# Replacing dynamic namespaces with explicit classes and named attributes for semaphores, resident tensors and kernel arguments

A Trainium2 kernel in raw Bass, reviewed for correctness before it was run.

## The reference

~~~python
import numpy as np
import jax
import jax.numpy as jnp
def _softmax(x, axis=-1):
    return jax.nn.softmax(x, axis=axis)
def _gelu(x):
    return jax.nn.gelu(x, approximate=True)
def _silu(x):
    return jax.nn.silu(x)
def _sigmoid(x):
    return jax.nn.sigmoid(x)
def _layernorm(x, axis=-1, eps=1e-05):
    m = jnp.mean(x, axis=axis, keepdims=True)
    v = jnp.var(x, axis=axis, keepdims=True)
    return (x - m) / jnp.sqrt(v + eps)
def _scatter_add(tgt, idx, src, axis=0):
    return tgt.at[idx].add(src)
def _segment_sum(src, seg, n):
    return jax.ops.segment_sum(src, seg, n)
kernel_name = 'mk_hybrid_d1_jaxref_r4_739cc8'
def setup_inputs(seed: int=0):
    np.random.seed(seed)
    _w = jnp.asarray
    def _L0_attn_a_setup():
        import jax, jax.numpy as jnp
        import numpy as np
        B, T, C, NF = (8, 512, 256, 64)
        EPS = 1e-06
        def mmnorm(x):
            return x / (jnp.max(jnp.abs(x), axis=-1, keepdims=True) + EPS)
        def _scanner(y, x, freq_W, freq_b, out_W, out_b):
            z = jnp.concatenate([y, x], axis=-1)
            f = z @ freq_W + freq_b
            z = jnp.concatenate([jnp.sin(f), jnp.cos(f)], -1) @ out_W + out_b
            return mmnorm(z)
        key = jax.random.key(seed)
        ks = jax.random.split(key, 8)
        def w(k, shape, fan_in):
            return jax.random.normal(k, shape, jnp.float32) * (1.0 / np.sqrt(fan_in))
        return {'x': jax.random.normal(ks[0], (B, T, C), jnp.float32), 'attn_W': w(ks[1], (C, 2 * C), C), 'attn_b': jnp.zeros((2 * C,), jnp.float32), 'freq_W': w(ks[2], (2 * C, NF), 2 * C), 'freq_b': jnp.zeros((NF,), jnp.float32), 'out_W': w(ks[3], (2 * NF, C), 2 * NF), 'out_b': jnp.zeros((C,), jnp.float32), 'proj_W': w(ks[4], (C, C), C), 'proj_b': jnp.zeros((C,), jnp.float32), 'identity': jax.random.uniform(ks[5], (C,), jnp.float32)}
    _L0_attn_a_in = _L0_attn_a_setup()
    def _L0_attn_b_setup():
        import jax, jax.numpy as jnp
        import numpy as np
        HID = 256
        HEADS = 16
        FEAT = 16
        HD = HID // HEADS
        EPS = 1e-05
        LN_EPS = 1e-05
        B, T = (1, 256)
        IU, JU = np.triu_indices(FEAT, 1)
        def _feature_map(x, gamma, beta):
            mu = x.mean(axis=-1, keepdims=True)
            var = ((x - mu) ** 2).mean(axis=-1, keepdims=True)
            xn = (x - mu) / jnp.sqrt(var + LN_EPS) * gamma + beta
            diag = xn * xn
            off = xn[..., IU] * xn[..., JU]
            return jnp.concatenate([diag * FEAT ** (-0.5), off * (2.0 / FEAT) ** 0.5], axis=-1)
        key = jax.random.key(seed)
        ks = jax.random.split(key, 5)
        s = 0.02
        return {'hidden_states': jax.random.normal(ks[0], (B, T, HID), dtype=jnp.float32), 'Wq': jax.random.normal(ks[1], (FEAT * HEADS, HID), dtype=jnp.float32) * s, 'Wk': jax.random.normal(ks[2], (FEAT * HEADS, HID), dtype=jnp.float32) * s, 'Wv': jax.random.normal(ks[3], (HEADS * HD, HID), dtype=jnp.float32) * s, 'Wo': jax.random.normal(ks[4], (HID, HEADS * HD), dtype=jnp.float32) * s, 'gamma': jnp.ones((FEAT,), dtype=jnp.float32), 'beta': jnp.zeros((FEAT,), dtype=jnp.float32)}
    _L0_attn_b_in = _L0_attn_b_setup()
    def _L0_ffn_setup():
        import jax, jax.numpy as jnp
        import numpy as np
        B, T, D = (2, 512, 256)
        DCD = 1024
        RET = 128
        NEXP = 1024
        NKEYS = 64
        H = 4
        KPH = 8
        key = jax.random.key(seed)
        ks = jax.random.split(key, 10)
        s = lambda k, shape, scale: jax.random.normal(k, shape, jnp.float32) * scale
        return {'hidden_states': jax.random.normal(ks[0], (B, T, D), jnp.float32), 'Wg': s(ks[1], (D, DCD), 0.02), 'bg': jnp.zeros((DCD,), jnp.float32), 'Wu': s(ks[2], (D, DCD), 0.02), 'bu': jnp.zeros((DCD,), jnp.float32), 'Wd': s(ks[3], (DCD, D), 0.02), 'bd': jnp.zeros((D,), jnp.float32), 'Wq': s(ks[4], (D, RET * H), 0.02), 'keys': s(ks[5], (H, NKEYS, 2, RET // 2), 0.02), 'down_embed': s(ks[6], (NEXP, D), 0.02), 'up_embed': s(ks[7], (NEXP, D), 0.02)}
    _L0_ffn_in = _L0_ffn_setup()
    _d = {'L0_attn_a_x': _L0_attn_a_in['x'], 'L0_attn_a_attn_W': _L0_attn_a_in['attn_W'], 'L0_attn_a_attn_b': _L0_attn_a_in['attn_b'], 'L0_attn_a_freq_W': _L0_attn_a_in['freq_W'], 'L0_attn_a_freq_b': _L0_attn_a_in['freq_b'], 'L0_attn_a_out_W': _L0_attn_a_in['out_W'], 'L0_attn_a_out_b': _L0_attn_a_in['out_b'], 'L0_attn_a_proj_W': _L0_attn_a_in['proj_W'], 'L0_attn_a_proj_b': _L0_attn_a_in['proj_b'], 'L0_attn_a_identity': _L0_attn_a_in['identity'], 'L0_attn_b_Wq': _L0_attn_b_in['Wq'], 'L0_attn_b_Wk': _L0_attn_b_in['Wk'], 'L0_attn_b_Wv': _L0_attn_b_in['Wv'], 'L0_attn_b_Wo': _L0_attn_b_in['Wo'], 'L0_attn_b_gamma': _L0_attn_b_in['gamma'], 'L0_attn_b_beta': _L0_attn_b_in['beta'], 'L0_ffn_Wg': _L0_ffn_in['Wg'], 'L0_ffn_bg': _L0_ffn_in['bg'], 'L0_ffn_Wu': _L0_ffn_in['Wu'], 'L0_ffn_bu': _L0_ffn_in['bu'], 'L0_ffn_Wd': _L0_ffn_in['Wd'], 'L0_ffn_bd': _L0_ffn_in['bd'], 'L0_ffn_Wq': _L0_ffn_in['Wq'], 'L0_ffn_keys': _L0_ffn_in['keys'], 'L0_ffn_down_embed': _L0_ffn_in['down_embed'], 'L0_ffn_up_embed': _L0_ffn_in['up_embed']}
    _x0 = _d['L0_attn_a_x']
    _d['L0_attn_a_x'] = jax.random.normal(jax.random.fold_in(jax.random.key(seed), 1), (8, 512, 256), dtype=_x0.dtype)
    del _x0
    return _d
def reference(L0_attn_a_x, L0_attn_a_attn_W, L0_attn_a_attn_b, L0_attn_a_freq_W, L0_attn_a_freq_b, L0_attn_a_out_W, L0_attn_a_out_b, L0_attn_a_proj_W, L0_attn_a_proj_b, L0_attn_a_identity, L0_attn_b_Wq, L0_attn_b_Wk, L0_attn_b_Wv, L0_attn_b_Wo, L0_attn_b_gamma, L0_attn_b_beta, L0_ffn_Wg, L0_ffn_bg, L0_ffn_Wu, L0_ffn_bu, L0_ffn_Wd, L0_ffn_bd, L0_ffn_Wq, L0_ffn_keys, L0_ffn_down_embed, L0_ffn_up_embed):
    def _L0_attn_a_ref(x, attn_W, attn_b, freq_W, freq_b, out_W, out_b, proj_W, proj_b, identity):
        import jax, jax.numpy as jnp
        import numpy as np
        B, T, C, NF = (8, 512, 256, 64)
        EPS = 1e-06
        def mmnorm(x):
            return x / (jnp.max(jnp.abs(x), axis=-1, keepdims=True) + EPS)
        def _scanner(y, x, freq_W, freq_b, out_W, out_b):
            z = jnp.concatenate([y, x], axis=-1)
            f = z @ freq_W + freq_b
            z = jnp.concatenate([jnp.sin(f), jnp.cos(f)], -1) @ out_W + out_b
            return mmnorm(z)
        b, t, c = x.shape
        qv = x @ attn_W + attn_b
        q, v = (qv[..., :c], qv[..., c:])
        n = 1
        while n < t:
            prev = jnp.concatenate([jnp.broadcast_to(identity, (b, n, c)), q[:, :t - n]], axis=1)
            q = _scanner(prev, q, freq_W, freq_b, out_W, out_b)
            n *= 2
        Y = q * v
        return Y @ proj_W + proj_b
    def _L0_attn_b_ref(hidden_states, Wq, Wk, Wv, Wo, gamma, beta):
        import jax, jax.numpy as jnp
        import numpy as np
        HID = 256
        HEADS = 16
        FEAT = 16
        HD = HID // HEADS
        EPS = 1e-05
        LN_EPS = 1e-05
        B, T = (1, 256)
        IU, JU = np.triu_indices(FEAT, 1)
        def _feature_map(x, gamma, beta):
            mu = x.mean(axis=-1, keepdims=True)
            var = ((x - mu) ** 2).mean(axis=-1, keepdims=True)
            xn = (x - mu) / jnp.sqrt(var + LN_EPS) * gamma + beta
            diag = xn * xn
            off = xn[..., IU] * xn[..., JU]
            return jnp.concatenate([diag * FEAT ** (-0.5), off * (2.0 / FEAT) ** 0.5], axis=-1)
        b, t, _ = hidden_states.shape
        q = (hidden_states @ Wq.T).reshape(b, t, HEADS, FEAT).transpose(0, 2, 1, 3)
        k = (hidden_states @ Wk.T).reshape(b, t, HEADS, FEAT).transpose(0, 2, 1, 3)
        v = (hidden_states @ Wv.T).reshape(b, t, HEADS, HD).transpose(0, 2, 1, 3)
        phi_q = _feature_map(q, gamma, beta)
        phi_k = _feature_map(k, gamma, beta)
        kv_cum = jnp.cumsum(phi_k[..., :, None] * v[..., None, :], axis=2)
        num = jnp.einsum('bhtf,bhtfd->bhtd', phi_q, kv_cum)
        den = jnp.einsum('bhtf,bhtf->bht', phi_q, jnp.cumsum(phi_k, axis=2))[..., None] + EPS
        y = (num / den).transpose(0, 2, 1, 3).reshape(b, t, HEADS * HD)
        return y @ Wo.T
    def _L0_ffn_ref(hidden_states, Wg, bg, Wu, bu, Wd, bd, Wq, keys, down_embed, up_embed):
        import jax, jax.numpy as jnp
        import numpy as np
        B, T, D = (2, 512, 256)
        DCD = 1024
        RET = 128
        NEXP = 1024
        NKEYS = 64
        H = 4
        KPH = 8
        b, t, d = hidden_states.shape
        q = (hidden_states @ Wq).reshape(b, t, 2, H, RET // 2)
        sim = jnp.einsum('btphn,hkpn->pbthk', q, keys)
        sc, ix = jax.lax.top_k(sim, KPH)
        sx, sy = (sc[0], sc[1])
        ixx, ixy = (ix[0], ix[1])
        all_sc = (sx[..., :, None] + sy[..., None, :]).reshape(b, t, H, KPH * KPH)
        all_ix = (ixx[..., :, None] * NKEYS + ixy[..., None, :]).reshape(b, t, H, KPH * KPH)
        scores, pk = jax.lax.top_k(all_sc, KPH)
        idx = jnp.take_along_axis(all_ix, pk, axis=-1)
        de = down_embed[idx]
        ue = up_embed[idx]
        w = jnp.einsum('btd,bthkd->bthk', hidden_states, de)
        w = jax.nn.silu(w) * jax.nn.softmax(scores, axis=-1)
        experts_states = jnp.einsum('bthk,bthkd->btd', w, ue)
        mlp = jax.nn.silu(hidden_states @ Wg + bg) * (hidden_states @ Wu + bu) @ Wd + bd
        return mlp + experts_states
    x = L0_attn_a_x
    x = x + _L0_attn_a_ref(_layernorm(x, axis=-1), L0_attn_a_attn_W, L0_attn_a_attn_b, L0_attn_a_freq_W, L0_attn_a_freq_b, L0_attn_a_out_W, L0_attn_a_out_b, L0_attn_a_proj_W, L0_attn_a_proj_b, L0_attn_a_identity)
    x = x + _L0_ffn_ref(_layernorm(x, axis=-1), L0_ffn_Wg, L0_ffn_bg, L0_ffn_Wu, L0_ffn_bu, L0_ffn_Wd, L0_ffn_bd, L0_ffn_Wq, L0_ffn_keys, L0_ffn_down_embed, L0_ffn_up_embed)
    x = x + _L0_attn_b_ref(_layernorm(x, axis=-1), L0_attn_b_Wq, L0_attn_b_Wk, L0_attn_b_Wv, L0_attn_b_Wo, L0_attn_b_gamma, L0_attn_b_beta)
    x = x + _L0_ffn_ref(_layernorm(x, axis=-1), L0_ffn_Wg, L0_ffn_bg, L0_ffn_Wu, L0_ffn_bu, L0_ffn_Wd, L0_ffn_bd, L0_ffn_Wq, L0_ffn_keys, L0_ffn_down_embed, L0_ffn_up_embed)
    return x
_drawn_inputs = setup_inputs
def setup_inputs(seed=0):
    import zlib
    import numpy as np
    out = dict(_drawn_inputs(seed))
    spreads = {'L0_attn_a_attn_b': (0.0, 0.1),
     'L0_attn_a_freq_b': (0.0, 0.1),
     'L0_attn_a_out_b': (0.0, 0.1),
     'L0_attn_a_proj_b': (0.0, 0.1),
     'L0_attn_b_gamma': (1.0, 0.6),
     'L0_attn_b_beta': (0.0, 0.8),
     'L0_ffn_bg': (0.0, 0.377),
     'L0_ffn_bu': (0.0, 0.374),
     'L0_ffn_bd': (0.0, 0.1)}
    factors = {'L0_attn_b_Wq': 4.85,
     'L0_attn_b_Wk': 4.751,
     'L0_attn_b_Wo': 2.706,
     'L0_ffn_Wq': 8.0,
     'L0_ffn_keys': 8.0,
     'L0_ffn_down_embed': 3.108,
     'L0_ffn_up_embed': 2.984}
    for name, (base, spread) in spreads.items():
        noise = np.random.default_rng([zlib.crc32(name.encode()), seed]).standard_normal(out[name].shape)
        drawn = base * np.exp(spread * noise) if base else spread * noise
        out[name] = jnp.asarray(drawn.astype(out[name].dtype))
    for name, factor in factors.items():
        out[name] = (out[name] * factor).astype(out[name].dtype)
    return out
~~~

## The kernel before

This version passed the check below.

Parts that the change does not touch are left out, as marked.

~~~python
from contextlib import ExitStack
from types import SimpleNamespace
import math
import concourse.bass as bass
from concourse import mybir
F32 = mybir.dt.float32
F32R = mybir.dt.float32r
BF16 = mybir.dt.bfloat16
U32 = mybir.dt.uint32
ACT = mybir.ActivationFunctionType
ALU = mybir.AluOpType
AX = mybir.AxisListType
P = 128
B, T, C = 8, 512, 256
KC = C // P
TJ = T // P
NF = 64
SHIFTS = [1 << s for s in range(9)]
TURN = 2.0 * math.pi
SIN_SCALE = 6.2831850
MAGIC = 1.5 * 2.0 ** 23
DCD, NEXP, H, NKEYS, KPH = 1024, 1024, 4, 64, 8
FC = DCD // P
NHI = NEXP // NKEYS
HEADS, FEAT = 16, 16
LN_EPS = 1e-5
BIAS = {}
_at = 0
for _name, _n in (("v", C), ("gq", P), ("z", C), ("gz", P), ("proj", C), ("bd", C), ("f", P), ("id", P)):
    BIAS[_name] = (_at, _at + _n)
    _at += _n
NBIAS = _at
START = 1
SCAN_SIGNALS = (
    "stats_ready mv_ready var_eps rstd_ready xn_ready xT_psum xT_ready z_psum v_ready gs_ready f_psum "
    "whole_ready turns_ready wave_ready peak_ready peak_eps scale_ready y_ready y_psum proj_psum x_added "
).split()
FFN_SIGNALS = (
    "stats_ready mv_ready var_eps rstd_ready xn_ready hT_psum hT_ready sim_psum sim_ready gu_psum "
    "gate_ready mid_ready w_psum reach_ready rank_step below_ready expo_ready total_ready ln_ready "
    "digits_ready turned_psum turned_ready ds_psum E_ready masked pool_sum mix_ready mix_used over_psum "
    "x_added mix_step "
).split()
ATTN_SIGNALS = (
    "stats_ready mv_ready var_eps rstd_ready xn_ready hT_psum hT_ready qkv_psum qk_ready v_ready "
    "feat_step squared var_ready rms_step rms_ready qk_normal hi_ready lo_ready turned_psum turned_ready "
    "score_psum U_ready U_masked y_psum den_step y_ready yT_psum proj_psum x_added "
).split()
def spread(ap, axis, n):
    out = ap.unsqueeze(axis)
    shape = list(out.shape)
    shape[axis] = n
    return out.to_broadcast(shape)
def setup(nc, w, io, sem):
    with ExitStack() as ctx:
        def tmp(name, shape, dt=F32):
            return ctx.enter_context(nc.sbuf_tensor(name, shape, dt))
        bank = [ctx.enter_context(nc.psum_tensor(f"setup_bank{i}", [P, 512], F32)) for i in range(4)]
        loaded = sem("loaded")
        ident_ready = sem("ident_ready")
        job_done, job_out = sem("job_done"), sem("job_out")
        bias_made, bias_moved = sem("bias_made"), sem("bias_moved")
        outw = tmp("outw", [P, C])
        freqw = tmp("freqw", [P, 4, NF])
        attnw = tmp("attnw", [P, KC, 2 * C])
        outwT = tmp("outwT", [P, KC, P])
        attnqT = tmp("attnqT", [P, KC, C])
        bq_col, bo_col, id_col = tmp("bq_col", [P, KC]), tmp("bo_col", [P, KC]), tmp("id_col", [P, KC])
        ffq = tmp("ffq", [P, KC, H, 2, NKEYS])
        ffqT = tmp("ffqT", [P, H, C])
        keys = tmp("keys_rows", [P, 2, P])
        keysT = tmp("keysT", [P, 2, P])
        de = tmp("de_rows", [P, FC, C])
        wrow = tmp("wrow", [P, 4, 2, C])
        brow = tmp("brow", [1, NBIAS])
        rest = tmp("rest", [1, NBIAS])
        parts = tmp("parts", [1, 3, NBIAS], BF16)
        fq_row = tmp("fq_row", [1, NF])
        loads = [
            (outw[:], io.out_W), (freqw[:], io.freq_W.rearrange("(k p) n -> p k n", p=P)),
            (attnw[:], io.attn_W.rearrange("(k p) n -> p k n", p=P)),
            (bq_col[:], io.attn_b[0:C].rearrange("(k p) -> p k", p=P)),
            (bo_col[:], io.out_b.rearrange("(k p) -> p k", p=P)),
            (id_col[:], io.identity.rearrange("(k p) -> p k", p=P)),
            (brow[0:1, BIAS["v"][0]:BIAS["v"][1]], io.attn_b[C:2 * C].unsqueeze(0)),
            (brow[0:1, BIAS["z"][0]:BIAS["z"][1]], io.out_b.unsqueeze(0)),
            (brow[0:1, BIAS["proj"][0]:BIAS["proj"][1]], io.proj_b.unsqueeze(0)),
            (brow[0:1, BIAS["bd"][0]:BIAS["bd"][1]], io.bd.unsqueeze(0)),
            (fq_row[:], io.freq_b.unsqueeze(0)),
            (w.wz[:], io.out_W), (w.wproj[:], io.proj_W.rearrange("(k p) n -> p k n", p=P)),
            (w.wv[:], io.attn_W[:, C:2 * C].rearrange("(k p) n -> p k n", p=P)),
            (keys[:], io.keys.rearrange("(a b) k q n -> (b k) a (q n)", a=2)),
            (de[:], io.down_embed.rearrange("(e p) c -> p e c", p=P)),
# ... lines 94 to 147 left out
        with nc.Block() as block:
            @block.sync
            def _(sp):
# ... lines 151 to 157 left out
                sp.wait_ge(bias_made, 1)
                sp.dma_start(w.bias3[:], parts[:]).then_inc(bias_moved, 16)
                sp.wait_ge(bias_moved, 16)
            @block.gpsimd
            def _(pool):
                steps = sem("pool_steps")
                pool.memset(w.ident[:], 0.0).then_inc(steps, 1)
                pool.memset(w.tri[:], 1.0).then_inc(steps, 1)
                pool.memset(w.ones3[:], 1.0)
                pool.memset(w.ones3b[:], 1.0)
                pool.memset(w.minus_half[:], -0.5)
                pool.memset(w.eps[:], LN_EPS)
                pool.memset(w.sel[:], 0.0).then_inc(steps, 1)
                pool.memset(w.selovf[:], 0.0).then_inc(steps, 1)
                pool.iota(w.iota_lo[:], pattern=[[1, NKEYS], [0, KPH]], base=0, channel_multiplier=0,
                          allow_small_or_imprecise_dtypes=True)
# ... lines 174 to 197 left out
            def _(pe):
                pe.wait_ge(loaded, 16 * len(loads))
                pe.wait_ge(ident_ready, 1)
                for n, (products, m, dst, scale) in enumerate(jobs):
# ... lines 202 to 205 left out
                    if products[0][1] is None:
                        pe.transpose(out, products[0][0], w.ident[:]).then_inc(job_done, 1)
                        turned_last = n
                        continue
# ... lines 210 to 244 left out
def scan_attention(nc, w, sem):
    with ExitStack() as ctx:
        def tmp(name, shape, dt=F32):
            return [ctx.enter_context(nc.sbuf_tensor(f"{name}{lane}", shape, dt)) for lane in range(2)]
        def psum(name, n):
            return [ctx.enter_context(nc.psum_tensor(f"{name}{lane}", [P, n], F32)) for lane in range(2)]
# ... lines 251 to 259 left out
        S = w.scan_signals
        NS = len(SHIFTS)
        ROUNDS = B // 2
# ... lines 263 to 266 left out
        with nc.Block() as block:
            @block.vector
            def _(dve):
                for b in range(B):
                    dve.wait_ge(w.x_loaded[b], 16)
                with dve.Fori(0, ROUNDS) as i:
                    for l in range(2):
                        for j in range(TJ):
                            dve.bn_stats(stats[l][:, j, :], w.x[:, bass.ds(i * 2 * TJ + l * TJ + j, 1), :]
                                         ).then_inc(S.stats_ready, 1)
                        dve.wait_ge(S.stats_ready, i * (2 * TJ) + (l + 1) * TJ + START)
                        dve.memset(pause[l][:], 0.0)
                        for j in range(TJ):
                            dve.bn_aggr(mv[l][:, j, :], stats[l][:, j, :]).then_inc(S.mv_ready, 1)
                    for l in range(2):
                        dve.wait_ge(S.rstd_ready, nth(i, 1, 0, l) + START)
                        for j in range(TJ):
                            dve.tensor_scalar(xn[l][:, j, :], w.x[:, bass.ds(i * 2 * TJ + l * TJ + j, 1), :],
                                              mv[l][:, j, 0:1], rstd[l][:, j:j + 1],
                                              ALU.subtract, ALU.mult).then_inc(S.xn_ready, 1)
                    for l in range(2):
                        dve.wait_ge(S.z_psum, nth(i, NS + 1, 0, l) + START)
                        dve.tensor_copy(gs[l][:], twice(gb[l])).then_inc(S.gs_ready, 1)
                    for s in range(NS):
                        for l in range(2):
                            dve.wait_ge(S.whole_ready, nth(i, NS, s, l) + START)
                            dve.scalar_tensor_tensor(out=turns[l][:], in0=whole[l][:], scalar=MAGIC, in1=fb[l][:],
                                                     op0=ALU.subtract, op1=ALU.subtract).then_inc(S.turns_ready, 1)
                        for l in range(2):
                            dve.wait_ge(S.z_psum, nth(i, NS + 1, s + 1, l) + START)
                            dve.tensor_reduce(peak[l][:], zb[l][:].rearrange("p (j c) -> p j c", c=C), AX.X, ALU.max,
                                              apply_absolute_value=True).then_inc(S.peak_ready, 1)
                            dve.wait_ge(S.peak_ready, nth(i, NS, s, l) + START)
                            dve.tensor_scalar(peak[l][:], peak[l][:], 1e-6, None, ALU.add).then_inc(S.peak_eps, 1)
                            dve.wait_ge(S.peak_eps, nth(i, NS, s, l) + START)
                            dve.reciprocal(scale[l][:], peak[l][:]).then_inc(S.scale_ready, 1)
                            dve.wait_ge(S.scale_ready, nth(i, NS, s, l) + START)
                            if s < NS - 1:
                                for j in range(TJ):
                                    g = dve.tensor_scalar(gs[l][:, 2 * j:2 * j + 2], twice(gb[l])[:, 2 * j:2 * j + 2],
                                                          scale[l][:, j:j + 1], None, ALU.mult)
                                g.then_inc(S.gs_ready, 1)
                            else:
                                dve.wait_ge(S.v_ready, nth(i, 1, 0, l) + START)
                                for j in range(TJ):
                                    dve.scalar_tensor_tensor(out=xn[l][:, j, :], in0=zb[l][:, j * C:(j + 1) * C],
                                                             scalar=scale[l][:, j:j + 1], in1=v[l][:, j, :],
                                                             op0=ALU.mult, op1=ALU.mult).then_inc(S.y_ready, 1)
                    for l in range(2):
                        dve.wait_ge(S.proj_psum, nth(i, 1, 0, l) + START)
                        xs = w.x[:, bass.ds((i * 2 + l) * TJ, TJ), :].rearrange("p j c -> p (j c)")
                        dve.tensor_tensor(xs, zb[l][:], xs, ALU.add).then_inc(S.x_added, 1)
            @block.gpsimd
            def _(pool):
# ... lines 321 to 409 left out
def experts_ffn(nc, w, sem, tag):
    with ExitStack() as ctx:
        def tmp(name, shape, dt=F32):
            return ctx.enter_context(nc.sbuf_tensor(f"{tag}_{name}", shape, dt))
        def psum(name, n):
            return ctx.enter_context(nc.psum_tensor(f"{tag}_{name}", [P, n], F32))
        G = TJ * H
        R = NHI + NKEYS
# ... lines 418 to 445 left out
        E = tmp("E", [P, 2, H, T])
        S = w.ffn_signals[tag]
        ROUNDS = B
        RANK_STEPS = 26
        MIX2 = 2 * TJ + FC + 1
        with nc.Block() as block:
# ... lines 452 to 598 left out
            def _(pe):
                with pe.Fori(0, ROUNDS) as i:
# ... lines 601 to 659 left out
                    for c in range(FC):
                        if c >= 2:
                            experts(c - 2)
                        for h in range(H):
# ... lines 664 to 668 left out
                            pe.matmul(bk[4 + n % 2], w.sel[:, c].rearrange("r a e -> r (a e)"), scoreT[0:R, h, :],
                                      start=True, stop=True).then_inc(S.ds_psum, 1)
                    experts(FC - 2)
                    experts(FC - 1)
            @block.scalar
            def _(act):
                with act.Fori(0, ROUNDS) as i:
                    act.wait_ge(S.hT_psum, i + 1 + START)
                    act.wait_ge(S.w_psum, i * FC + START)
                    act.activation(hT[:].rearrange("p k t -> p (k t)"), bk01[:], ACT.Copy).then_inc(S.hT_ready, 1)
                    act.wait_ge(S.ds_psum, i * (FC * H) + START)
                    for t in range(TJ):
                        act.wait_ge(S.sim_psum, i * TJ + t + 1 + START)
                        act.activation(sim_row[:, t * 512:(t + 1) * 512], bk[2 + t % 2], ACT.Copy).then_inc(S.sim_ready, 1)
                    def gates(f):
                        act.wait_ge(S.gu_psum, i * FC + f + 1 + START)
                        if f >= 2:
                            act.wait_ge(S.mid_ready, i * FC + f - 1 + START)
                        act.activation(gate[:, f % 2, :], bk[4] if f % 2 == 0 else bk[0], ACT.Silu,
                                       bias=w.bg[:, f:f + 1]).then_inc(S.gate_ready, 1)
                    for f in range(TJ):
                        gates(f)
                    act.wait_ge(S.below_ready, i + 1 + START)
                    act.activation(expo[:], below[:], ACT.Exp).then_inc(S.expo_ready, 1)
                    act.wait_ge(S.total_ready, i + 1 + START)
                    act.activation(ln_total[:], total[:], ACT.Ln).then_inc(S.ln_ready, 1)
                    for f in range(TJ, FC):
                        gates(f)
                    act.wait_ge(S.mix_ready, i * FC + START)
                    for c in range(FC):
                        act.wait_ge(S.w_psum, i * FC + c + 1 + START)
                        act.activation(reach[:, c, :], bk[(4, 5, 0, 1)[c % 4]], ACT.Silu).then_inc(S.reach_ready, 1)
                    for h in range(H):
                        rows = R + 1 if h == 0 else R
                        act.wait_ge(S.turned_psum, i * H + h + 1 + START)
                        act.activation(scoreT[0:rows, h, :], bk[2 + h % 2][0:rows, :], ACT.Copy).then_inc(S.turned_ready, 1)
                        act.activation(digitsT[:, h, :], bk[h % 2].bitcast(BF16)[0:R, 0:T], ACT.Copy
                                       ).then_inc(S.turned_ready, 1)
                    for c in range(FC):
                        if c >= 2:
                            act.wait_ge(S.mix_used, i * FC + c - 1 + START)
                        for h in range(H):
                            n = c * H + h
                            act.wait_ge(S.ds_psum, i * (FC * H) + n + 1 + START)
                            act.activation(E[:, c % 2, h], bk[4 + n % 2], ACT.Exp).then_inc(S.E_ready, 1)
def linear_attention(nc, w, sem):
    with ExitStack() as ctx:
        def tmp(name, shape, dt=F32):
            return ctx.enter_context(nc.sbuf_tensor(f"b_{name}", shape, dt))
        def psum(name, n):
            return ctx.enter_context(nc.psum_tensor(f"b_{name}", [P, n], F32))
        COL = [0, 640, 1024, 512]
        NCOL = 1280
        NG = 2 * HEADS
        HP = HEADS // 2
        QH = 4
# ... lines 725 to 740 left out
        U = tmp("U", [P, 2, NCOL])
        den, inv = tmp("den", [P, TJ, QH]), tmp("inv", [P, TJ, QH])
        S = w.attn_signals
        consts = sem("b_consts")
        STEPS = 5
# ... lines 746 to 750 left out
        with nc.Block() as block:
            @block.vector
            def _(dve):
                dve.memset(va[:], 1.0).then_inc(consts, 1)
                dve.memset(eps16[:], LN_EPS * FEAT).then_inc(consts, 1)
                dve.memset(half[:], -0.5).then_inc(consts, 1)
                dve.tensor_scalar(w.gamma[:], w.gamma[:], math.sqrt(FEAT), None, ALU.mult).then_inc(consts, 1)
                dve.wait_ge(consts, 4)
                with dve.Fori(0, B) as i:
                    for j in range(TJ):
                        dve.bn_stats(stats[:, j, :], w.x[:, bass.ds(i * TJ + j, 1), :]).then_inc(S.stats_ready, 1)
                    dve.wait_ge(S.stats_ready, i * TJ + TJ + START)
                    dve.memset(pause[:], 0.0)
                    for j in range(TJ):
                        dve.bn_aggr(mv[:, j, :], stats[:, j, :]).then_inc(S.mv_ready, 1)
                    dve.wait_ge(S.rstd_ready, i + 1 + START)
                    for j in range(TJ):
                        dve.tensor_scalar(xn[:, j, :], w.x[:, bass.ds(i * TJ + j, 1), :], mv[:, j, 0:1],
                                          rstd[:, j:j + 1], ALU.subtract, ALU.mult).then_inc(S.xn_ready, 1)
                    for t in range(TJ):
                        dve.wait_ge(S.qkv_psum, i * TJ + t + 1 + START)
                        dve.wait_ge(S.qk_ready, i * TJ + t + 1 + START)
                        dve.tensor_copy(va[:, t, :, 0:FEAT],
                                        score[t % 2][:, 512:512 + C].rearrange("p (h f) -> p h f", f=FEAT)
                                        ).then_inc(S.v_ready, 1)
                    dve.wait_ge(S.qk_ready, i * TJ + TJ + START)
                    dve.tensor_reduce(sums[:], qk[:], AX.X, ALU.add).then_inc(S.feat_step, 1)
                    dve.wait_ge(S.feat_step, i * STEPS + 1 + START)
                    dve.scalar_tensor_tensor(out=qk[:], in0=spread(sums[:], 2, FEAT), scalar=-1.0 / FEAT, in1=qk[:],
                                             op0=ALU.mult, op1=ALU.add).then_inc(S.feat_step, 1)
                    dve.wait_ge(S.squared, i + 1 + START)
                    dve.tensor_reduce(rms[:], squares, AX.X, ALU.add).then_inc(S.var_ready, 1)
                    dve.wait_ge(S.rms_ready, i + 1 + START)
                    dve.tensor_tensor(qk[:], qk[:], spread(rms[:], 2, FEAT), ALU.mult).then_inc(S.feat_step, 1)
                    dve.wait_ge(S.feat_step, i * STEPS + 3 + START)
                    dve.tensor_tensor(qk[:], qk[:], spread(w.gamma[:], 1, TJ * NG), ALU.mult).then_inc(S.feat_step, 1)
                    dve.wait_ge(S.feat_step, i * STEPS + 4 + START)
                    dve.tensor_tensor(qk[:], qk[:], spread(w.beta[:], 1, TJ * NG), ALU.add).then_inc(S.feat_step, 1)
                    dve.wait_ge(S.hi_ready, i * (2 * TJ) + 2 * TJ + START)
                    heads = qk[:].rearrange("p (t m h) f -> p t m h f", m=2, h=HEADS)
                    for m, (hi, lo) in enumerate((((0, 1), (2, 3)), ((0, 2), (1, 3)))):
                        for t in range(TJ):
                            part = stacked[m][:, t]
                            for s in lo:
                                one = dve.tensor_tensor(part[:, :, s, :], heads[:, t, m], part[:, :, 0, :],
                                                        ALU.subtract)
                            one.then_inc(S.lo_ready, 1)
                    for u in range(1, 2 * HP, 2):
                        dve.wait_ge(S.turned_psum, i * (2 * HP) + u + 1 + START)
                        dve.tensor_copy(qkT[u % 2][:, u // 2, :], bank_of(u)).then_inc(S.turned_ready, 1)
                    for n in range(HEADS // QH):
                        dve.wait_ge(S.y_psum, i * HEADS + QH * (n + 1) + START)
                        y = yb[n % 2][:, 0:TJ * QH * V1].rearrange("p (t h f) -> p t h f", t=TJ, f=V1)
                        dve.tensor_scalar(den[:], y[:, :, :, FEAT], 1e-5, None, ALU.add).then_inc(S.den_step, 1)
                        dve.wait_ge(S.den_step, i * (2 * HEADS // QH) + 2 * n + 1 + START)
                        dve.reciprocal(inv[:], den[:]).then_inc(S.den_step, 1)
                        dve.wait_ge(S.den_step, i * (2 * HEADS // QH) + 2 * n + 2 + START)
                        out = xn[:].rearrange("p t (h f) -> p t h f", f=FEAT)[:, :, QH * n:QH * (n + 1), :]
                        dve.tensor_tensor(out, y[:, :, :, 0:FEAT], spread(inv[:], 3, FEAT), ALU.mult
                                          ).then_inc(S.y_ready, 1)
                    dve.wait_ge(S.proj_psum, i + 1 + START)
                    xs = w.x[:, bass.ds(i * TJ, TJ), :].rearrange("p j c -> p (j c)")
                    dve.tensor_tensor(xs, score[1][:, 0:TJ * C], xs, ALU.add).then_inc(S.x_added, 1)
            @block.gpsimd
            def _(pool):
                pool.wait_ge(consts, 4)
                with pool.Fori(0, B) as i:
                    pool.wait_ge(S.xn_ready, i * TJ + START)
                    pool.wait_ge(S.mv_ready, i * TJ + TJ + START)
                    pool.tensor_tensor(rstd[:], mv[:, :, 1], w.eps[:, 0:TJ], ALU.add).then_inc(S.var_eps, 1)
                    pool.wait_ge(S.var_eps, i + 1 + START)
                    pool.tensor_tensor(rstd[:], rstd[:], w.minus_half[:, 0:TJ], ALU.pow).then_inc(S.rstd_ready, 1)
                    pool.wait_ge(S.var_ready, i + 1 + START)
                    pool.tensor_tensor(rms[:], rms[:], eps16[:], ALU.add).then_inc(S.rms_step, 1)
                    pool.wait_ge(S.rms_step, i + 1 + START)
                    pool.tensor_tensor(rms[:], rms[:], half[:], ALU.pow).then_inc(S.rms_ready, 1)
                    for h in range(HEADS):
                        pool.wait_ge(S.U_ready, i * HEADS + h + 1 + START)
                        for at in COL:
                            diagonal = U[:, h % 2, at:at + P]
                            last = pool.tensor_tensor(diagonal, diagonal, w.tri[:], ALU.mult)
                        last.then_inc(S.U_masked, 1)
            @block.tensor
            def _(pe):
# ... lines 835 to 840 left out
                with pe.Fori(0, B) as i:
                    pe.wait_ge(S.xn_ready, i * TJ + TJ + START)
                    turn(xn, score[0]).then_inc(S.hT_psum, 1)
                    pe.wait_ge(S.hT_ready, i * 2 + 1 + START)
                    pe.wait_ge(S.x_added, i + START)
                    for t in range(TJ):
                        if t >= 2:
                            pe.wait_ge(S.v_ready, i * TJ + t - 1 + START)
                        for out, weights in ((score[t % 2][:, 0:512], w.wqk), (score[t % 2][:, 512:512 + C], w.wvb)):
                            for k in range(KC):
                                mm = pe.matmul(out, hT[:, k, t * P:(t + 1) * P], weights[:, k, :],
                                               start=(k == 0), stop=(k == KC - 1))
                        mm.then_inc(S.qkv_psum, 1)
                    pe.wait_ge(S.v_ready, i * TJ + TJ + START)
                    for u in range(2 * HP):
                        m, hp = u % 2, u // 2
                        if u == 0:
                            pe.wait_ge(S.lo_ready, i * (2 * TJ) + 2 * TJ + START)
                        if u >= 6:
                            pe.wait_ge(S.turned_ready if m else S.qk_normal, i * HP + (u - 6) // 2 + 1 + START)
                        for t in range(TJ):
                            mm = pe.transpose(bank_of(u)[:, t * P:(t + 1) * P],
                                              stacked[m][:, t, 2 * hp:2 * hp + 2].rearrange("p h s f -> p (h s f)"),
                                              w.ident[:])
                        mm.then_inc(S.turned_psum, 1)
                    def scores(h):
                        rows = slice(64 * (h % 2), 64 * (h % 2) + 64)
                        if h == 0:
                            pe.wait_ge(S.turned_ready, i * HP + HP + START)
                            pe.wait_ge(S.qk_normal, i * HP + HP + START)
                        if h >= 2:
                            pe.wait_ge(S.U_ready, i * HEADS + h - 1 + START)
                        for n, kb in enumerate((0, 3, 1, 2)):
                            mm = pe.matmul(score[h % 2][:, COL[kb]:COL[kb] + T - kb * P],
                                           qkT[1][rows, h // 2, kb * P:(kb + 1) * P], qkT[0][rows, h // 2, kb * P:T],
                                           start=(kb != 1), stop=True, skip_group_check=(kb == 1))
                        mm.then_inc(S.score_psum, 1)
                    def outputs(h):
                        pe.wait_ge(S.U_masked, i * HEADS + h + 1 + START)
                        if h % QH == 0 and h >= 2 * QH:
                            pe.wait_ge(S.y_ready, i * (HEADS // QH) + h // QH - 1 + START)
                        for qb in range(TJ):
                            at = (qb * QH + h % QH) * V1
                            for kb in range(qb + 1):
                                c = COL[kb] + (qb - kb) * P
                                mm = pe.matmul(yb[(h // QH) % 2][:, at:at + V1], U[:, h % 2, c:c + P], va[:, kb, h, :],
                                               start=(kb == 0), stop=(kb == qb))
                        mm.then_inc(S.y_psum, 1)
                    scores(0)
                    for h in range(HEADS):
                        if h + 1 < HEADS:
                            scores(h + 1)
                        outputs(h)
                    pe.wait_ge(S.y_ready, i * (HEADS // QH) + HEADS // QH + START)
                    turn(xn, score[0]).then_inc(S.yT_psum, 1)
                    pe.wait_ge(S.hT_ready, i * 2 + 2 + START)
                    for j in range(TJ):
                        for k in range(KC):
                            mm = pe.matmul(score[1][:, j * C:(j + 1) * C], hT[:, k, j * P:(j + 1) * P], w.wo[:, k, :],
                                           start=(k == 0), stop=(k == KC - 1))
                    mm.then_inc(S.proj_psum, 1)
            @block.scalar
            def _(act):
                with act.Fori(0, B) as i:
                    act.wait_ge(S.hT_psum, i + 1 + START)
                    act.activation(hT[:].rearrange("p k t -> p (k t)"), score[0][:, 0:KC * T], ACT.Copy
                                   ).then_inc(S.hT_ready, 1)
                    for t in range(TJ):
                        act.wait_ge(S.qkv_psum, i * TJ + t + 1 + START)
                        act.activation(qk[:, t * NG:(t + 1) * NG, :].rearrange("p g f -> p (g f)"),
                                       score[t % 2][:, 0:512], ACT.Copy).then_inc(S.qk_ready, 1)
                    act.wait_ge(S.feat_step, i * STEPS + 2 + START)
                    act.activation(squares, qk[:], ACT.Square).then_inc(S.squared, 1)
                    act.wait_ge(S.feat_step, i * STEPS + 5 + START)
                    act.wait_ge(S.var_ready, i + 1 + START)
                    heads = qk[:].rearrange("p (t m h) f -> p t m h f", m=2, h=HEADS)
                    for m, second in ((0, 1), (1, 2)):
                        for t in range(TJ):
                            part = stacked[m][:, t].bitcast(F32R)
                            act.activation(part[:, :, 0, :], heads[:, t, m], ACT.Copy)
                            act.activation(part[:, :, second, :], heads[:, t, m], ACT.Copy).then_inc(S.hi_ready, 1)
                    for u in range(0, 2 * HP, 2):
                        act.wait_ge(S.turned_psum, i * (2 * HP) + u + 1 + START)
                        act.activation(qkT[0][:, u // 2, :], bank_of(u), ACT.Copy).then_inc(S.qk_normal, 1)
                    for h in range(HEADS):
                        act.wait_ge(S.score_psum, i * HEADS + h + 1 + START)
                        if h >= 2:
                            act.wait_ge(S.y_psum, i * HEADS + h - 1 + START)
                        act.activation(U[:, h % 2, :], score[h % 2][:, 0:NCOL], ACT.Square, scale=0.25
                                       ).then_inc(S.U_ready, 1)
                    act.wait_ge(S.yT_psum, i + 1 + START)
                    act.activation(hT[:].rearrange("p k t -> p (k t)"), score[0][:, 0:KC * T], ACT.Copy
                                   ).then_inc(S.hT_ready, 1)
def program(nc, io, phases=("a", "f1", "b", "f2")):
    with ExitStack() as ctx:
        def sb(name, shape, dt=F32):
            return ctx.enter_context(nc.sbuf_tensor(name, shape, dt))
        def sem(name):
            return ctx.enter_context(nc.semaphore(name))
        w = SimpleNamespace(
            x=sb("x", [P, B * TJ, C]), ident=sb("ident", [P, P]), identb=sb("identb", [P, P], BF16), tri=sb("tri", [P, P]),
            ones3=sb("ones3", [3, P], BF16), ones3b=sb("ones3b", [3, T], BF16), bias3=sb("bias3", [3, NBIAS], BF16),
            minus_half=sb("minus_half", [P, 32]), eps=sb("eps", [P, 32]),
            wg=sb("wg", [P, KC, DCD]), wu=sb("wu", [P, KC, DCD]), wd=sb("wd", [P, FC, C]),
            deT=sb("deT", [P, KC, NEXP]), ue=sb("ue", [P, FC, C]), wsim=sb("wsim", [P, KC, 2 * H * NKEYS]),
            bg=sb("bg", [P, FC]), bu=sb("bu", [P, FC]),
            iota_lo=sb("iota_lo", [P, NKEYS, KPH], BF16), rank_weight=sb("rank_weight", [P, NKEYS, KPH], BF16),
            sel=sb("sel", [NHI + NKEYS, FC, 2, NKEYS]), selb=sb("selb", [NHI + NKEYS, FC, 2, NKEYS], BF16),
            selovf=sb("selovf", [NHI + NKEYS + 1, P]),
            wqk=sb("wqk", [P, KC, 2 * C]), wvb=sb("wvb", [P, KC, C]), wo=sb("wo", [P, KC, C]),
            gamma=sb("gamma", [P, FEAT]), beta=sb("beta", [P, FEAT]),
        )
        def signals(tag, names):
            return SimpleNamespace(**{n: sem(f"{tag}_{n}") for n in names})
        w.scan_signals, w.attn_signals = signals("a", SCAN_SIGNALS), signals("b", ATTN_SIGNALS)
        w.ffn_signals = {tag: signals(tag, FFN_SIGNALS) for tag in ("f1", "f2")}
        w.all_signals = [s for group in (w.scan_signals, w.attn_signals, *w.ffn_signals.values())
                         for s in group.__dict__.values()]
        w.x_loaded = [sem(f"x_loaded{b}") for b in range(B)]
        with ExitStack() as scan_ctx:
            for name, shape in (("wv", [P, KC, C]), ("gq", [P, KC, P]), ("wz", [P, C]), ("gz", [P, P]),
                                ("wproj", [P, KC, C])):
                w.__dict__[name] = scan_ctx.enter_context(nc.sbuf_tensor(name, shape, F32))
            setup(nc, w, io, sem)
            scan_attention(nc, w, sem)
        if "f1" in phases:
            experts_ffn(nc, w, sem, "f1")
        if "b" in phases:
            linear_attention(nc, w, sem)
        if "f2" in phases:
            experts_ffn(nc, w, sem, "f2")
        out_stored = sem("out_stored")
        with nc.Block() as block:
            @block.sync
            def _(sp):
                for b in range(B):
                    sp.dma_start(io.out[b].rearrange("(j p) c -> p j c", p=P),
                                 w.x[:, b * TJ:(b + 1) * TJ, :]).then_inc(out_stored, 16)
                sp.wait_ge(out_stored, 16 * B)
_NAMES = {
    "L0_attn_a_x": "x", "L0_attn_a_attn_W": "attn_W", "L0_attn_a_attn_b": "attn_b", "L0_attn_a_freq_W": "freq_W",
    "L0_attn_a_freq_b": "freq_b", "L0_attn_a_out_W": "out_W", "L0_attn_a_out_b": "out_b",
    "L0_attn_a_proj_W": "proj_W", "L0_attn_a_proj_b": "proj_b", "L0_attn_a_identity": "identity",
    "L0_attn_b_Wq": "b_Wq", "L0_attn_b_Wk": "b_Wk", "L0_attn_b_Wv": "b_Wv", "L0_attn_b_Wo": "b_Wo",
    "L0_attn_b_gamma": "gamma", "L0_attn_b_beta": "beta", "L0_ffn_Wg": "Wg", "L0_ffn_bg": "bg", "L0_ffn_Wu": "Wu",
    "L0_ffn_bu": "bu", "L0_ffn_Wd": "Wd", "L0_ffn_bd": "bd", "L0_ffn_Wq": "ffn_Wq", "L0_ffn_keys": "keys",
    "L0_ffn_down_embed": "down_embed", "L0_ffn_up_embed": "up_embed",
}
def kernel(**inputs):
    import numpy as _np
    import concourse.bacc as _bacc
    from concourse.bass_utils import run_bass_kernel_spmd as _run
    nc = _bacc.Bacc("TRN2", target_bir_lowering=False, num_devices=1)
    io, arrays = SimpleNamespace(), {}
    for name, short in _NAMES.items():
        a = _np.ascontiguousarray(inputs[name])
        arrays[f"in_{name}"] = a
        t = nc.dram_tensor(f"in_{name}", a.shape, mybir.dt.from_np(a.dtype), kind="ExternalInput").ap()
        io.__dict__[short] = t
    io.out = nc.dram_tensor("out_x", (B, T, C), F32, kind="ExternalOutput").ap()
    program(nc, io)
    return _run(nc, [arrays], core_ids=[0]).results[0]["out_x"]
~~~

## The change

The change makes every name the kernel uses visible in the source. The semaphore groups become the small classes `ScanSignals`, `FfnSignals` and `AttnSignals`. Resident SBUF tensors are assigned to `w` one attribute at a time, and the DRAM arguments are bound by position in `arguments`. The instruction streams of setup, the scan, the expert layers and the linear attention are meant to stay as they were.

~~~diff
--- before.py
+++ after.py
@@ -1,6 +1,5 @@
 from contextlib import ExitStack
-from types import SimpleNamespace
 import math
 import concourse.bass as bass
 from concourse import mybir
 F32 = mybir.dt.float32
@@ -30,23 +29,48 @@
     BIAS[_name] = (_at, _at + _n)
     _at += _n
 NBIAS = _at
 START = 1
-SCAN_SIGNALS = (
-    "stats_ready mv_ready var_eps rstd_ready xn_ready xT_psum xT_ready z_psum v_ready gs_ready f_psum "
-    "whole_ready turns_ready wave_ready peak_ready peak_eps scale_ready y_ready y_psum proj_psum x_added "
-).split()
-FFN_SIGNALS = (
-    "stats_ready mv_ready var_eps rstd_ready xn_ready hT_psum hT_ready sim_psum sim_ready gu_psum "
-    "gate_ready mid_ready w_psum reach_ready rank_step below_ready expo_ready total_ready ln_ready "
-    "digits_ready turned_psum turned_ready ds_psum E_ready masked pool_sum mix_ready mix_used over_psum "
-    "x_added mix_step "
-).split()
-ATTN_SIGNALS = (
-    "stats_ready mv_ready var_eps rstd_ready xn_ready hT_psum hT_ready qkv_psum qk_ready v_ready "
-    "feat_step squared var_ready rms_step rms_ready qk_normal hi_ready lo_ready turned_psum turned_ready "
-    "score_psum U_ready U_masked y_psum den_step y_ready yT_psum proj_psum x_added "
-).split()
+class Named:
+    pass
+class ScanSignals:
+    def __init__(self, sem, tag):
+        self.all = [sem(f"{tag}_{n}") for n in (
+            "stats_ready mv_ready var_eps rstd_ready xn_ready xT_psum xT_ready z_psum v_ready gs_ready "
+            "f_psum whole_ready turns_ready wave_ready peak_ready peak_eps scale_ready y_ready y_psum "
+            "proj_psum x_added "
+        ).split()]
+        (self.stats_ready, self.mv_ready, self.var_eps, self.rstd_ready, self.xn_ready, self.xT_psum,
+         self.xT_ready, self.z_psum, self.v_ready, self.gs_ready, self.f_psum, self.whole_ready,
+         self.turns_ready, self.wave_ready, self.peak_ready, self.peak_eps, self.scale_ready, self.y_ready,
+         self.y_psum, self.proj_psum, self.x_added) = self.all
+class FfnSignals:
+    def __init__(self, sem, tag):
+        self.all = [sem(f"{tag}_{n}") for n in (
+            "stats_ready mv_ready var_eps rstd_ready xn_ready hT_psum hT_ready sim_psum sim_ready "
+            "gu_psum gate_ready mid_ready w_psum reach_ready rank_step below_ready expo_ready "
+            "total_ready ln_ready digits_ready turned_psum turned_ready ds_psum E_ready masked pool_sum "
+            "mix_ready mix_used over_psum x_added mix_step "
+        ).split()]
+        (self.stats_ready, self.mv_ready, self.var_eps, self.rstd_ready, self.xn_ready, self.hT_psum,
+         self.hT_ready, self.sim_psum, self.sim_ready, self.gu_psum, self.gate_ready, self.mid_ready,
+         self.w_psum, self.reach_ready, self.rank_step, self.below_ready, self.expo_ready, self.total_ready,
+         self.ln_ready, self.digits_ready, self.turned_psum, self.turned_ready, self.ds_psum, self.E_ready,
+         self.masked, self.pool_sum, self.mix_ready, self.mix_used, self.over_psum, self.x_added,
+         self.mix_step) = self.all
+class AttnSignals:
+    def __init__(self, sem, tag):
+        self.all = [sem(f"{tag}_{n}") for n in (
+            "stats_ready mv_ready var_eps rstd_ready xn_ready hT_psum hT_ready qkv_psum qk_ready "
+            "v_ready feat_step squared var_ready rms_step rms_ready qk_normal hi_ready lo_ready "
+            "turned_psum turned_ready score_psum U_ready U_masked y_psum den_step y_ready yT_psum "
+            "proj_psum x_added "
+        ).split()]
+        (self.stats_ready, self.mv_ready, self.var_eps, self.rstd_ready, self.xn_ready, self.hT_psum,
+         self.hT_ready, self.qkv_psum, self.qk_ready, self.v_ready, self.feat_step, self.squared,
+         self.var_ready, self.rms_step, self.rms_ready, self.qk_normal, self.hi_ready, self.lo_ready,
+         self.turned_psum, self.turned_ready, self.score_psum, self.U_ready, self.U_masked, self.y_psum,
+         self.den_step, self.y_ready, self.yT_psum, self.proj_psum, self.x_added) = self.all
 def spread(ap, axis, n):
     out = ap.unsqueeze(axis)
     shape = list(out.shape)
     shape[axis] = n
@@ -936,32 +960,32 @@
         def sb(name, shape, dt=F32):
             return ctx.enter_context(nc.sbuf_tensor(name, shape, dt))
         def sem(name):
             return ctx.enter_context(nc.semaphore(name))
-        w = SimpleNamespace(
-            x=sb("x", [P, B * TJ, C]), ident=sb("ident", [P, P]), identb=sb("identb", [P, P], BF16), tri=sb("tri", [P, P]),
-            ones3=sb("ones3", [3, P], BF16), ones3b=sb("ones3b", [3, T], BF16), bias3=sb("bias3", [3, NBIAS], BF16),
-            minus_half=sb("minus_half", [P, 32]), eps=sb("eps", [P, 32]),
-            wg=sb("wg", [P, KC, DCD]), wu=sb("wu", [P, KC, DCD]), wd=sb("wd", [P, FC, C]),
-            deT=sb("deT", [P, KC, NEXP]), ue=sb("ue", [P, FC, C]), wsim=sb("wsim", [P, KC, 2 * H * NKEYS]),
-            bg=sb("bg", [P, FC]), bu=sb("bu", [P, FC]),
-            iota_lo=sb("iota_lo", [P, NKEYS, KPH], BF16), rank_weight=sb("rank_weight", [P, NKEYS, KPH], BF16),
-            sel=sb("sel", [NHI + NKEYS, FC, 2, NKEYS]), selb=sb("selb", [NHI + NKEYS, FC, 2, NKEYS], BF16),
-            selovf=sb("selovf", [NHI + NKEYS + 1, P]),
-            wqk=sb("wqk", [P, KC, 2 * C]), wvb=sb("wvb", [P, KC, C]), wo=sb("wo", [P, KC, C]),
-            gamma=sb("gamma", [P, FEAT]), beta=sb("beta", [P, FEAT]),
-        )
-        def signals(tag, names):
-            return SimpleNamespace(**{n: sem(f"{tag}_{n}") for n in names})
-        w.scan_signals, w.attn_signals = signals("a", SCAN_SIGNALS), signals("b", ATTN_SIGNALS)
-        w.ffn_signals = {tag: signals(tag, FFN_SIGNALS) for tag in ("f1", "f2")}
-        w.all_signals = [s for group in (w.scan_signals, w.attn_signals, *w.ffn_signals.values())
-                         for s in group.__dict__.values()]
+        w = Named()
+        w.x = sb("x", [P, B * TJ, C])
+        w.ident, w.identb, w.tri = sb("ident", [P, P]), sb("identb", [P, P], BF16), sb("tri", [P, P])
+        w.ones3, w.ones3b = sb("ones3", [3, P], BF16), sb("ones3b", [3, T], BF16)
+        w.minus_half, w.eps = sb("minus_half", [P, 32]), sb("eps", [P, 32])
+        w.iota_lo, w.rank_weight = sb("iota_lo", [P, NKEYS, KPH], BF16), sb("rank_weight", [P, NKEYS, KPH], BF16)
+        w.sel, w.selb = sb("sel", [NHI + NKEYS, FC, 2, NKEYS]), sb("selb", [NHI + NKEYS, FC, 2, NKEYS], BF16)
+        w.selovf = sb("selovf", [NHI + NKEYS + 1, P])
+        w.bias3 = sb("bias3", [3, NBIAS], BF16)
+        w.wg, w.wu, w.wd = sb("wg", [P, KC, DCD]), sb("wu", [P, KC, DCD]), sb("wd", [P, FC, C])
+        w.deT, w.ue, w.wsim = sb("deT", [P, KC, NEXP]), sb("ue", [P, FC, C]), sb("wsim", [P, KC, 2 * H * NKEYS])
+        w.bg, w.bu = sb("bg", [P, FC]), sb("bu", [P, FC])
+        w.wqk, w.wvb, w.wo = sb("wqk", [P, KC, 2 * C]), sb("wvb", [P, KC, C]), sb("wo", [P, KC, C])
+        w.gamma, w.beta = sb("gamma", [P, FEAT]), sb("beta", [P, FEAT])
+        w.scan_signals, w.attn_signals = ScanSignals(sem, "a"), AttnSignals(sem, "b")
+        w.ffn_signals = {"f1": FfnSignals(sem, "f1"), "f2": FfnSignals(sem, "f2")}
+        w.all_signals = (w.scan_signals.all + w.attn_signals.all + w.ffn_signals["f1"].all
+                         + w.ffn_signals["f2"].all)
         w.x_loaded = [sem(f"x_loaded{b}") for b in range(B)]
         with ExitStack() as scan_ctx:
-            for name, shape in (("wv", [P, KC, C]), ("gq", [P, KC, P]), ("wz", [P, C]), ("gz", [P, P]),
-                                ("wproj", [P, KC, C])):
-                w.__dict__[name] = scan_ctx.enter_context(nc.sbuf_tensor(name, shape, F32))
+            def scan_sb(name, shape):
+                return scan_ctx.enter_context(nc.sbuf_tensor(name, shape, F32))
+            w.wv, w.gq, w.wproj = scan_sb("wv", [P, KC, C]), scan_sb("gq", [P, KC, P]), scan_sb("wproj", [P, KC, C])
+            w.wz, w.gz = scan_sb("wz", [P, C]), scan_sb("gz", [P, P])
             setup(nc, w, io, sem)
             scan_attention(nc, w, sem)
         if "f1" in phases:
             experts_ffn(nc, w, sem, "f1")
@@ -976,27 +1000,52 @@
                 for b in range(B):
                     sp.dma_start(io.out[b].rearrange("(j p) c -> p j c", p=P),
                                  w.x[:, b * TJ:(b + 1) * TJ, :]).then_inc(out_stored, 16)
                 sp.wait_ge(out_stored, 16 * B)
-_NAMES = {
-    "L0_attn_a_x": "x", "L0_attn_a_attn_W": "attn_W", "L0_attn_a_attn_b": "attn_b", "L0_attn_a_freq_W": "freq_W",
-    "L0_attn_a_freq_b": "freq_b", "L0_attn_a_out_W": "out_W", "L0_attn_a_out_b": "out_b",
-    "L0_attn_a_proj_W": "proj_W", "L0_attn_a_proj_b": "proj_b", "L0_attn_a_identity": "identity",
-    "L0_attn_b_Wq": "b_Wq", "L0_attn_b_Wk": "b_Wk", "L0_attn_b_Wv": "b_Wv", "L0_attn_b_Wo": "b_Wo",
-    "L0_attn_b_gamma": "gamma", "L0_attn_b_beta": "beta", "L0_ffn_Wg": "Wg", "L0_ffn_bg": "bg", "L0_ffn_Wu": "Wu",
-    "L0_ffn_bu": "bu", "L0_ffn_Wd": "Wd", "L0_ffn_bd": "bd", "L0_ffn_Wq": "ffn_Wq", "L0_ffn_keys": "keys",
-    "L0_ffn_down_embed": "down_embed", "L0_ffn_up_embed": "up_embed",
-}
+def arguments(args, out):
+    io = Named()
+    (io.x, io.attn_W, io.attn_b, io.freq_W, io.freq_b, io.out_W, io.out_b, io.proj_W, io.proj_b,
+     io.identity, io.b_Wq, io.b_Wk, io.b_Wv, io.b_Wo, io.gamma, io.beta, io.Wg, io.bg, io.Wu, io.bu,
+     io.Wd, io.bd, io.ffn_Wq, io.keys, io.down_embed, io.up_embed) = args
+    io.out = out
+    return io
+_INPUTS = (
+    "L0_attn_a_x",
+    "L0_attn_a_attn_W",
+    "L0_attn_a_attn_b",
+    "L0_attn_a_freq_W",
+    "L0_attn_a_freq_b",
+    "L0_attn_a_out_W",
+    "L0_attn_a_out_b",
+    "L0_attn_a_proj_W",
+    "L0_attn_a_proj_b",
+    "L0_attn_a_identity",
+    "L0_attn_b_Wq",
+    "L0_attn_b_Wk",
+    "L0_attn_b_Wv",
+    "L0_attn_b_Wo",
+    "L0_attn_b_gamma",
+    "L0_attn_b_beta",
+    "L0_ffn_Wg",
+    "L0_ffn_bg",
+    "L0_ffn_Wu",
+    "L0_ffn_bu",
+    "L0_ffn_Wd",
+    "L0_ffn_bd",
+    "L0_ffn_Wq",
+    "L0_ffn_keys",
+    "L0_ffn_down_embed",
+    "L0_ffn_up_embed",
+)
 def kernel(**inputs):
     import numpy as _np
     import concourse.bacc as _bacc
     from concourse.bass_utils import run_bass_kernel_spmd as _run
     nc = _bacc.Bacc("TRN2", target_bir_lowering=False, num_devices=1)
-    io, arrays = SimpleNamespace(), {}
-    for name, short in _NAMES.items():
+    args, arrays = [], {}
+    for name in _INPUTS:
         a = _np.ascontiguousarray(inputs[name])
         arrays[f"in_{name}"] = a
-        t = nc.dram_tensor(f"in_{name}", a.shape, mybir.dt.from_np(a.dtype), kind="ExternalInput").ap()
-        io.__dict__[short] = t
-    io.out = nc.dram_tensor("out_x", (B, T, C), F32, kind="ExternalOutput").ap()
-    program(nc, io)
+        args.append(nc.dram_tensor(f"in_{name}", a.shape, mybir.dt.from_np(a.dtype), kind="ExternalInput").ap())
+    out = nc.dram_tensor("out_x", (B, T, C), F32, kind="ExternalOutput").ap()
+    program(nc, arguments(args, out))
     return _run(nc, [arrays], core_ids=[0]).results[0]["out_x"]
~~~

## The check

The check is the build for the chip, then a run in the instruction-level simulator with its race detector on. The run must end, and the outputs must be finite and agree with the reference within bounds. The ways it can end:

A. it passes
B. a data race: two accesses to the same memory (SBUF, PSUM or DRAM) that nothing orders, a PSUM bank conflict among them
C. a semaphore race: a wait that different increments can meet, or an increment or clear that is not ordered with a wait and can change what the wait sees
D. deadlock or hang: instructions wait on each other for ever, whether the build finds the cycle, the simulator stops, or the run times out
E. NaN or inf turns up in an output or on the way
F. wrong values: finite, but they differ from the reference by more than the check allows
G. a read of memory that was never written or still holds another tile's data, or an access out of bounds
H. the build refuses the kernel: no space, an operand or instruction that the hardware rules do not allow, or a check of the builder such as low-precision accumulation
I. the chip stops the program with an error

## The review, before the run

No engine code is edited. The hunks cover the import, the signal tables, the head of `program`, and the argument binding. A fault must therefore come from a name bound to the wrong object, a missing or extra object, or a layout shift caused by the new allocation order.

**Semaphore unpacking (highest risk).** Each class creates a list from a string and unpacks it by position. One transposed pair would give a race or a hang.
- `ScanSignals`: 21 names in the string and 21 targets, from `stats_ready` to `x_added`. Compared one by one, including the run `z_psum, v_ready, gs_ready, f_psum, whole_ready, turns_ready, wave_ready`. They agree.
- `FfnSignals`: 31 and 31. The tail `masked pool_sum mix_ready mix_used over_psum x_added mix_step` is in the same order on both sides.
- `AttnSignals`: 29 and 29. The similar names `var_ready, rms_step, rms_ready, qk_normal, hi_ready, lo_ready` and `den_step, y_ready, yT_psum, proj_psum` line up.

Even a swap made consistently within one group would only rename two semaphores. Both sides of each handshake read the same `S.` attribute, and all start from the same value.

**Initial value `START = 1`.** Waits such as `act.wait_ge(S.w_psum, i * FC + START)` need every signal raised once beforehand. The only collection visible for that is `w.all_signals`. Before, it held scan, attention, f1, f2 in creation order. The new sum `w.scan_signals.all + w.attn_signals.all + w.ffn_signals["f1"].all + w.ffn_signals["f2"].all` has the same order, 21 + 29 + 31 + 31 = 112 entries, each once. Both versions are lists. Increments and waits per trip are unchanged.

**Semaphore names and number.** `sem(f"{tag}_{n}")` gives the same names. The tags are still a, b, f1 and f2, created in that order, and `w.x_loaded` follows as before. The semaphore budget is unchanged.

**Resident tensors.** All 27 attributes of the old `w` are present, with equal shapes and dtypes. BF16 remains on `identb`, `ones3`, `ones3b`, `bias3`, `iota_lo`, `rank_weight` and `selb`. The five scan tensors keep their shapes: `wv`, `wproj` `[P, KC, C]`, `gq` `[P, KC, P]`, `wz` `[P, C]`, `gz` `[P, P]`.

**Addresses.** `bias3`, the constants and `wproj` change places in the order, which also shifts the tensors from `wg` to `bu` and `wz` and `gz`.
- Every per-partition size is a multiple of 32 bytes (`bg` 32, `gamma` 64, `bias3` 3072). Totals stay at 100,800 bytes resident plus 6,656 for the scan, and element alignment is kept.
- Start partitions do not change.
- No shown access pattern relies on two tensors being neighbours.

**SBUF reuse between phases.** The scan tensors still live in `scan_ctx`, opened before `setup` and closed before `experts_ffn`. The later overlay covers the same range, separated by the same `nc.Block()` boundaries. Only offsets inside the 6,656 bytes differ.

**Arguments.** `_INPUTS` has 26 names and `arguments` unpacks 26. Pairs that could be confused agree: `L0_attn_b_Wq` with `io.b_Wq`, `L0_ffn_Wq` with `io.ffn_Wq`, `Wg, bg, Wu, bu, Wd, bd`, and `gamma, beta`. `io.out` is set from `out`. DRAM tensors are created in the same order under the same names.

**Python.**
- The list comprehension in `__init__` sees `sem` and `tag` as locals.
- `Named` has an ordinary `__dict__`, so an omitted line that uses `__dict__` still works.
- `w.ffn_signals[tag]` is still a dict.
- A remaining use of `SimpleNamespace`, `SCAN_SIGNALS` or `_NAMES` in omitted code would raise a name error. All visible uses are replaced, and those globals belonged to `program` and `kernel`.

**PSUM, numerics, uninitialised reads.** No matmul flag, bank, scale or memset changes, so the earlier passing run carries over.

The place that deserves the least trust is the positional unpacking in `FfnSignals`. It was checked name by name and holds.

Chances: A 96%, B 0.5%, C 0.5%, D 0.7%, E 0.2%, F 0.6%, G 0.4%, H 1%, I 0.1%.

Forecast: A.

## The result

The version passed the check.

## Which parts matter

Each of these was run through the same check:

- the change without its part at lines 2 to 2 (from `from types import SimpleNamespace`) of the kernel before: passed the check

## Why

The diff edits no instruction of any engine stream. What can break is the binding of names to objects, the number of objects, and the SBUF layout.

**Semaphore groups.** Each class makes one list and unpacks it into `self`. The counts agree: 21 names and 21 targets in `ScanSignals`, 31 and 31 in `FfnSignals`, 29 and 29 in `AttnSignals`, each name once.
- A count that differed would stop the unpacking in Python.
- Two exchanged targets within one class would be harmless, as far as the printed lines show. Producer and consumer both go through the same attribute, as in `.then_inc(S.gate_ready, 1)`, so only the printed name would be wrong.
- The harmful slip is sharing. With one `FfnSignals` object for both expert phases, the wait `act.wait_ge(S.hT_psum, i + 1 + START)` would reach 9 on the last f1 trip. The first f2 trip needs only 2 and would pass early (not run). The line `{"f1": FfnSignals(sem, "f1"), "f2": FfnSignals(sem, "f2")}` keeps them apart.

**The starting credit.** Waits such as `act.wait_ge(S.w_psum, i * FC + START)` need 1 on the first trip. `w.all_signals` is presumably what the omitted lines raise.
- The new sum holds 21 + 29 + 31 + 31 = 112 semaphores in the old order.
- Leaving out `w.ffn_signals["f2"].all` would, on that reading, hang f2 (not run).
- Keeping `group.__dict__.values()` would also have picked up the attribute `all`, a list among semaphores (not run). Using `.all` avoids that.

**Arguments.** Here a swap of two inputs of equal shape and dtype would be silent until the values are compared, because position alone ties `_INPUTS` to `arguments`.
- There are 26 names and 26 targets, and the order agrees throughout.
- Exchanging `io.bg` and `io.bu` would keep shape and dtype and give wrong values (not run). The same holds for `io.down_embed` and `io.up_embed`, and for `io.gamma` and `io.beta`.

**Resident tensors.** All 27 are present with the same shape and dtype.
- The sizes still add up to 100,800 bytes per partition.
- `bias3`, the constants and the scan tensors after `gq` come in a new order. Every size is a multiple of 32 bytes, so sequential packing keeps element alignment.

**Lifetime.** `scan_sb` enters its tensors into `scan_ctx`, as before, so their 6,656 bytes return after `scan_attention`. Entering them into `ctx` would keep them for the later phases. Whether those would still fit cannot be told from the printed lines (not run).

**The import.** With `from types import SimpleNamespace` kept, the version passed. Without it, it also passed. So no code that ran still needs the import, and its removal has no effect on the check.

**Not settled.** No run breaks a binding, so the consequences above are reasoned. The consumer of `w.all_signals` and the allocator's placement rule are not printed. The pass shows that no overlap or ordering fault was detected with the new layout, not that any order of allocation would do.

## On a chip

No chip run is shown. The change moves SBUF addresses and otherwise leaves the printed instructions as they were; the SBUF page of the Trainium skill asks that an operand start at a multiple of its element size, which sizes in multiples of 32 bytes keep under sequential packing. Anything already open for the earlier version on a chip stays open.

## The review in hindsight

The forecast was right. What decided it was the opening step: no engine code is edited, so only bindings, object counts and layout can fail. The counts 21, 31, 29, the 112 collected semaphores, the 27 tensors and the 26 arguments then left no fault in the printed lines.

The ranking of the risks has a real flaw. The review says of the unpacking, "One transposed pair would give a race or a hang", and a few lines later that a swap "would only rename two semaphores". The second statement is the correct one, since every printed use goes through the attribute or the collected list. `FfnSignals` was therefore not the place that deserved the least trust.

That place was the positional binding in `arguments`. Pairs of equal shape such as `io.bg` and `io.bu` could be exchanged there with no error until the comparison of values. The review counted the names and checked several confusable pairs, among them `bg` and `bu`, but did not name `down_embed` and `up_embed`. The whole order does agree, so the conclusion was not harmed.

The review left open whether omitted code still used `SimpleNamespace`. The run without the import answers that for all code that ran.

## What to carry to other kernels

When dynamic namespaces are replaced by explicit names, check the objects and not only the names: the number created, which phases share one, and whether a collected list of all semaphores still holds each exactly once.
Positional unpacking is most dangerous where the values differ but shapes and dtypes agree, as with kernel inputs. Among semaphores that are interchangeable at creation, treated alike in any collected list and otherwise reached through the same attribute by every user, an exchange changes only a label.
If allocation order changes, compare total bytes, alignment and the context that ends each tensor's life.
